# Folding the low part of the edge scale into the gathered message rows, and the row-scaling pipeline across Scalar, Vector and Tensor engines for the aggregation phase

A Trainium2 kernel in raw Bass, reviewed for correctness before it was run.

## The reference

~~~python
import numpy as np
import jax
import jax.numpy as jnp
def _softmax(x, axis=-1):
    return jax.nn.softmax(x, axis=axis)
def _gelu(x):
    return jax.nn.gelu(x, approximate=True)
def _silu(x):
    return jax.nn.silu(x)
def _sigmoid(x):
    return jax.nn.sigmoid(x)
def _layernorm(x, axis=-1, eps=1e-05):
    m = jnp.mean(x, axis=axis, keepdims=True)
    v = jnp.var(x, axis=axis, keepdims=True)
    return (x - m) / jnp.sqrt(v + eps)
def _scatter_add(tgt, idx, src, axis=0):
    return tgt.at[idx].add(src)
def _segment_sum(src, seg, n):
    return jax.ops.segment_sum(src, seg, n)
kernel_name = 'mk_gnn_ffn_d1_gnn_r8_6c62c5'
def setup_inputs(seed: int=0):
    np.random.seed(seed)
    _w = jnp.asarray
    def _rec_inputs():
        import jax
        import jax.numpy as jnp
        _gk = jax.random.key(seed)
        x = -6.415e-05 + 1 * jax.random.normal(jax.random.fold_in(_gk, 1), (1250, 1024), jnp.float32)
        src = jax.random.randint(jax.random.fold_in(_gk, 2), (20000,), 0, 1250, jnp.int32)
        dst = jnp.minimum((1250 * jax.random.uniform(jax.random.fold_in(_gk, 3), (20000,)) ** 2.0).astype(jnp.int32), 9999)
        _o = jnp.argsort(dst, stable=True)
        src = src[_o]
        dst = dst[_o]
        edge_type_8 = jax.random.randint(jax.random.fold_in(_gk, 12), (20000,), 0, 8, jnp.int32)
        return (x, src, dst, edge_type_8)
    x, src, dst, edge_type_8 = _rec_inputs()
    def _L0_gnn_setup():
        import jax, jax.numpy as jnp
        import numpy as np
        N, D, R, E = (1250, 1024, 8, 10000)
        def _rgcn(x, edge_index, edge_type, weight, root, bias):
            src, dst = (edge_index[0], edge_index[1])
            msgs = x[src]
            out = x @ root + bias
            n = x.shape[0]
            for r in range(weight.shape[0]):
                mask = (edge_type == r).astype(x.dtype)
                sums = jax.ops.segment_sum(msgs * mask[:, None], dst, num_segments=n)
                cnt = jax.ops.segment_sum(mask, dst, num_segments=n)
                mean = sums / jnp.maximum(cnt, 1.0)[:, None]
                out = out + mean @ weight[r]
            return out
        key = jax.random.key(seed)
        ks = jax.random.split(key, 8)
        s = 1.0 / np.sqrt(D)
        x = jax.random.normal(ks[0], (N, D), dtype=jnp.float32)
        edge_index = jax.random.randint(ks[1], (2, E), 0, N, dtype=jnp.int64)
        edge_type = jax.random.randint(ks[2], (E,), 0, R, dtype=jnp.int64)
        weight = jax.random.normal(ks[3], (R, D, D), dtype=jnp.float32) * s
        root = jax.random.normal(ks[4], (D, D), dtype=jnp.float32) * s
        bias = jnp.zeros((D,), dtype=jnp.float32)
        w_gate = jax.random.normal(ks[5], (2 * D, D), dtype=jnp.float32) * (1.0 / np.sqrt(2 * D))
        b_gate = jnp.zeros((D,), dtype=jnp.float32)
        return {'x': x, 'edge_index': edge_index, 'edge_type': edge_type, 'weight': weight, 'root': root, 'bias': bias, 'w_gate': w_gate, 'b_gate': b_gate}
    _L0_gnn_all = _L0_gnn_setup()
    _L0_gnn_in = {k: v for k, v in _L0_gnn_all.items() if k in ('weight', 'root', 'bias', 'w_gate', 'b_gate')}
    del _L0_gnn_all
    def _L0_ffn_setup():
        import jax, jax.numpy as jnp
        import numpy as np
        import math
        E = 16
        TOP_K = 2
        D = 1024
        F = 512
        SH = 256
        key = jax.random.key(seed)
        ks = jax.random.split(key, 10)
        s = lambda k, shape, fan: jax.random.normal(k, shape, jnp.float32) / np.sqrt(fan)
        return {'x': jax.random.normal(ks[0], (32, 256, D), jnp.float32), 'gate_w': s(ks[1], (E, D), D), 'up_w': s(ks[2], (E, F, D), D), 'up_b': s(ks[3], (E, F), D), 'gw': s(ks[4], (E, F, D), D), 'gb': s(ks[5], (E, F), D), 'down_w': s(ks[6], (E, D, F), F), 'down_b': s(ks[7], (E, D), F), 'sh_gate_w': s(ks[8], (SH, D), D), 'sh_up_w': s(ks[9], (SH, D), D), 'sh_down_w': s(jax.random.fold_in(key, 11), (D, SH), SH)}
    _L0_ffn_all = _L0_ffn_setup()
    _L0_ffn_in = {k: v for k, v in _L0_ffn_all.items() if k in ('gate_w', 'up_w', 'up_b', 'gw', 'gb', 'down_w', 'down_b', 'sh_gate_w', 'sh_up_w', 'sh_down_w')}
    del _L0_ffn_all
    return {'x': x, 'src': src, 'dst': dst, 'edge_type_8': edge_type_8, 'L0_gnn_weight': _L0_gnn_in['weight'], 'L0_gnn_root': _L0_gnn_in['root'], 'L0_gnn_bias': _L0_gnn_in['bias'], 'L0_gnn_w_gate': _L0_gnn_in['w_gate'], 'L0_gnn_b_gate': _L0_gnn_in['b_gate'], 'L0_ffn_gate_w': _L0_ffn_in['gate_w'], 'L0_ffn_up_w': _L0_ffn_in['up_w'], 'L0_ffn_up_b': _L0_ffn_in['up_b'], 'L0_ffn_gw': _L0_ffn_in['gw'], 'L0_ffn_gb': _L0_ffn_in['gb'], 'L0_ffn_down_w': _L0_ffn_in['down_w'], 'L0_ffn_down_b': _L0_ffn_in['down_b'], 'L0_ffn_sh_gate_w': _L0_ffn_in['sh_gate_w'], 'L0_ffn_sh_up_w': _L0_ffn_in['sh_up_w'], 'L0_ffn_sh_down_w': _L0_ffn_in['sh_down_w']}
def reference(x, src, dst, edge_type_8, L0_gnn_weight, L0_gnn_root, L0_gnn_bias, L0_gnn_w_gate, L0_gnn_b_gate, L0_ffn_gate_w, L0_ffn_up_w, L0_ffn_up_b, L0_ffn_gw, L0_ffn_gb, L0_ffn_down_w, L0_ffn_down_b, L0_ffn_sh_gate_w, L0_ffn_sh_up_w, L0_ffn_sh_down_w):
    import jax
    import jax.numpy as jnp
    def _L0_gnn_ref(x, edge_index, edge_type, weight, root, bias, w_gate, b_gate):
        import jax, jax.numpy as jnp
        import numpy as np
        N, D, R, E = (1250, 1024, 8, 10000)
        def _rgcn(x, edge_index, edge_type, weight, root, bias):
            src, dst = (edge_index[0], edge_index[1])
            msgs = x[src]
            out = x @ root + bias
            n = x.shape[0]
            for r in range(weight.shape[0]):
                mask = (edge_type == r).astype(x.dtype)
                sums = jax.ops.segment_sum(msgs * mask[:, None], dst, num_segments=n)
                cnt = jax.ops.segment_sum(mask, dst, num_segments=n)
                mean = sums / jnp.maximum(cnt, 1.0)[:, None]
                out = out + mean @ weight[r]
            return out
        u = _rgcn(x, edge_index, edge_type, weight, root, bias)
        z = jnp.concatenate([u, x], axis=1) @ w_gate + b_gate
        h = jnp.tanh(u) * z + x * (1.0 - z)
        return h
    def _L0_ffn_ref(x, gate_w, up_w, up_b, gw, gb, down_w, down_b, sh_gate_w, sh_up_w, sh_down_w):
        import jax, jax.numpy as jnp
        import numpy as np
        import math
        E = 16
        TOP_K = 2
        D = 1024
        F = 512
        SH = 256
        B, S, Dm = x.shape
        h = x.reshape(-1, Dm)
        T = h.shape[0]
        scores = jax.nn.sigmoid(h @ gate_w.T)
        cap = math.ceil(T / E * TOP_K)
        topk_score, topk_ids = jax.lax.top_k(scores.T, cap)
        xin = h[topk_ids]
        up = jnp.einsum('ecd,efd->ecf', xin, up_w) + up_b[:, None, :]
        g = jnp.einsum('ecd,efd->ecf', xin, gw) + gb[:, None, :]
        eo = jax.nn.silu(g) * up
        eo = jnp.einsum('ecf,edf->ecd', eo, down_w) + down_b[:, None, :]
        flat = (eo * topk_score[..., None]).reshape(-1, Dm)
        out = jnp.zeros_like(h).at[topk_ids.reshape(-1)].add(flat)
        out = out.reshape(B, S, Dm)
        shared = jax.nn.silu(jnp.einsum('bsd,fd->bsf', x, sh_gate_w)) * jnp.einsum('bsd,fd->bsf', x, sh_up_w)
        shared = jnp.einsum('bsf,df->bsd', shared, sh_down_w)
        return out + shared
    edge_index = jnp.stack([src, dst])
    x = x + _L0_gnn_ref(_layernorm(x, axis=-1), edge_index, edge_type_8, L0_gnn_weight, L0_gnn_root, L0_gnn_bias, L0_gnn_w_gate, L0_gnn_b_gate)
    x = x + _L0_ffn_ref(_layernorm(x, axis=-1)[None], L0_ffn_gate_w, L0_ffn_up_w, L0_ffn_up_b, L0_ffn_gw, L0_ffn_gb, L0_ffn_down_w, L0_ffn_down_b, L0_ffn_sh_gate_w, L0_ffn_sh_up_w, L0_ffn_sh_down_w)[0]
    return x
_drawn_inputs = setup_inputs
def setup_inputs(seed=0):
    import zlib
    import numpy as np
    out = dict(_drawn_inputs(seed))
    spreads = {'L0_gnn_bias': (0.0, 0.1), 'L0_gnn_b_gate': (0.0, 0.1)}
    factors = {'L0_ffn_up_b': 8.0, 'L0_ffn_gb': 7.76, 'L0_ffn_down_b': 3.391}
    for name, (base, spread) in spreads.items():
        noise = np.random.default_rng([zlib.crc32(name.encode()), seed]).standard_normal(out[name].shape)
        drawn = base * np.exp(spread * noise) if base else spread * noise
        out[name] = jnp.asarray(drawn.astype(out[name].dtype))
    for name, factor in factors.items():
        out[name] = (out[name] * factor).astype(out[name].dtype)
    return out
~~~

## The kernel before

This version passed the check below.

Parts that the change does not touch are left out, as marked.

~~~python
import concourse.bass as bass
from concourse import mybir
from contextlib import ExitStack
FP32 = mybir.dt.float32
FP16 = mybir.dt.float16
I32 = mybir.dt.int32
U32 = mybir.dt.uint32
ALU = mybir.AluOpType
ACT = mybir.ActivationFunctionType
AX_X = mybir.AxisListType.X
P = 128
N = 1250
D = 1024
NT = -(-N // P)
NP = NT * P
LAST = N - (NT - 1) * P
KD = D // P
HALF = D // 2
R = 8
E = 20000
EPART = 125
ECOL = E // EPART
GROUP = 2 * P
NG = (E + NT * (GROUP - 1)) // GROUP
ST = 2 * NG
NX = 16
F = 512
KF = F // P
SH = 256
KS = SH // P
CAP = -(-2 * N // NX)
REST = CAP - P
TOP8 = -(-CAP // 8)
EPS = 1e-5
WSC = 64.0
SSC = 1024.0
HALVES = 2 * (R + 3)
M_ROOT, M_GX, M_GU = 2 * R, 2 * R + 2, 2 * R + 4
CW = 2
CPH = KD // CW
COUNT_MAT = 3
TQ = NP // 5
SUNITS = KS * (NP // TQ)
MARK = -1.0e30
def build(nc, x, src, dst, etype, wall, bias, b_gate, gate_wT, upT, up_b, gT, gb, downT, down_b,
          sgT, suT, sdT, out):
    ctx = ExitStack()
    with ctx:
        FIXED = 196608
        MEM = ctx.enter_context(nc.sbuf_tensor("mem", [P, (FIXED + 16128) // 2], FP16))
# ... lines 51 to 65 left out
        XT, ZX, ACC, WB, WST, RING = 0, 40960, 81920, 122880, 155648, 163840
# ... lines 67 to 90 left out
        ones16 = at(RING + 24832, [P], FP16)
        tot16 = at(RING + 25088, [16], FP16)
        tot = at(RING + 25120, [4, NT], FP32)
        toti = at(RING + 25280, [NT], I32)
        iota_g = at(RING + 25344, [NG], FP32, 1)
        gmapf = at(RING + 25696, [NG], FP32, 1)
        ones10 = at(RING + 26048, [NT], FP32)
        is_type = at(RING + 26112, [ST, R], FP16)
        cnt = at(RING + 28928, [NT * R], FP32)
        rinv = at(RING + 29248, [NT * R], FP32)
        gw32 = at(RING + 29568, [KD, NX], FP32)
        s_h16 = at(RING + 30080, [ST], FP16)
        up_pair = at(WST, [2, 2, D], FP16)
        uT = at(WST + 8192, [2, 2, KD, P], FP16)
        xt2 = at(WST + 16384, [2, D], FP32)
        xn2 = at(WST + 24576, [2, D], FP32)
        h_pair = at(WST + 32768, [2, 2, D], FP16)
        off = FIXED
        def fixed(shape, dt, parts=P):
            nonlocal off
            v = at(off, shape, dt, parts)
            n = 1
            for s in shape:
                n *= s
            off += (n * (2 if dt == FP16 else 4) + 31) // 32 * 32
            assert off <= FIXED + 16128
            return v
        rec = fixed([ST, 4], I32)
        dloc = fixed([ST], FP32)
        etf = fixed([ST], FP32)
        s_lo = etf
        s_all = fixed([ST], FP32)
        gmap = fixed([NG], I32, 1)
        iota16 = fixed([P], FP16)
        ident = fixed([P], FP16)
        ident32 = fixed([16], FP32, 16)
        stats = fixed([2, 2, 6], FP32)
        mv = fixed([NT, 2], FP32)
        nr_y = fixed([NT], FP32)
        nr_t = fixed([NT], FP32)
        rstd = fixed([NT], FP32)
        nmr = fixed([NT], FP32)
        mv2 = fixed([2], FP32)
        nr2 = fixed([4], FP32)
        ln2 = fixed([2, 2], FP32)
        gw = fixed([2, KD, NX], FP16)
        ub_s = fixed([NX, KF], FP32)
        gb_s = fixed([NX, KF], FP32)
        gbh = fixed([NX, KF], FP32)
        sco_e = fixed([2], FP32)
        SLOTS = off
        stile = fixed([8, 2, P], FP16)
        yst = fixed([2, 2, HALF], FP16)
        bgate = at(SLOTS + 4096, [D], FP32)
        sc = at(SLOTS, [NP], FP32, NX)
        top_v = at(SLOTS + 5120, [TOP8 * 8], FP32, NX)
        top_i = at(SLOTS + 5760, [TOP8 * 8], U32, NX)
        top_f = at(SLOTS + 6400, [2, TOP8 * 8], FP32, NX)
        idx = at(SLOTS + 7680, [2, NX], I32)
        sco = at(SLOTS + 7808, [2, NX], FP32)
        sc_work = at(FIXED, [NP], FP32, NX)
        EW1 = ACC + 2 * 3 * 4096 * 2
        EST = ACC + 2 * 2 * 3 * 4096 * 2
        ew = at(ACC, [2, 2, 3 * 4096], FP16)
# ... lines 155 to 169 left out
        PT = [ctx.enter_context(nc.psum_tensor(f"pt{i}", [P, D], FP16))[:, :] for i in range(2)]
        PU = [ctx.enter_context(nc.psum_tensor(f"pu{i}", [P, 512], FP32))[:, :] for i in range(2)]
        PG = [[ctx.enter_context(nc.psum_tensor(f"pg{i}{j}", [P, 512], FP32))[:, :] for j in range(2)] for i in range(2)]
        y_tab = nc.dram_tensor("y_tab", [R * NP, 2 * D], FP16, kind="Internal").ap()
        rec_tab = nc.dram_tensor("rec_tab", [P * ST, 4], I32, kind="Internal").ap()
        rinv_tab = nc.dram_tensor("rinv_tab", [NP * R, 1], FP32, kind="Internal").ap()
        h_tab = nc.dram_tensor("h_tab", [NP, 2 * D], FP16, kind="Internal").ap()
        sem = lambda name: ctx.enter_context(nc.semaphore(name))
        x_in = [sem(f"x_in{t}") for t in range(NT)]
        edges_in = sem("edges_in"); small_in = sem("small_in"); bias_in = sem("bias_in"); bgate_in = sem("bgate_in")
        consts = sem("consts"); dve = sem("dve"); pool_own = sem("pool_own")
        mv_set = sem("mv_set"); ln1_set = sem("ln1_set"); xn_hi = sem("xn_hi"); xn_lo = sem("xn_lo")
        xt_done = sem("xt_done"); xT_hi = sem("xT_hi"); xT_lo = sem("xT_lo"); gw_hi = sem("gw_hi"); gw_lo = sem("gw_lo")
        wst_in = [sem("wst_in0"), sem("wst_in1")]; w_hi = sem("w_hi"); w_lo = sem("w_lo")
        unit_done = sem("unit_done"); y_hi = sem("y_hi"); pu_free = [sem("pu_free0"), sem("pu_free1")]
        y_out = [sem("y_out0"), sem("y_out1")]
        tot_set = sem("tot_set"); prefix_done = sem("prefix_done"); pos_set = sem("pos_set")
        rec0_set = sem("rec0_set"); rec0_out = sem("rec0_out"); rec_out = sem("rec_out"); rec_in = sem("rec_in")
        st_set = sem("st_set"); grp_done = sem("grp_done"); pg_free = [sem("pg_free0"), sem("pg_free1")]
        tables_used = sem("tables_used"); rinv_set = sem("rinv_set"); rinv_out = sem("rinv_out"); s_in = sem("s_in")
        row_in = [sem(f"row_in{b}") for b in range(8)]
        acc_all = sem("acc_all")
        u_hi = sem("u_hi"); u_lo = sem("u_lo"); tu_done = sem("tu_done"); uT_set = sem("uT_set")
        x2_in = [sem("x2_in0"), sem("x2_in1")]; xn_set = sem("xn_set"); tanh_set = sem("tanh_set")
        xx_set = sem("xx_set"); d_set = sem("d_set"); mm_done = sem("mm_done"); z_set = sem("z_set")
        x1_set = sem("x1_set"); h_set = sem("h_set"); h_hi = sem("h_hi"); h_lo = sem("h_lo")
        th_done = sem("th_done"); hT_set = sem("hT_set"); h_out = [sem("h_out0"), sem("h_out1")]
        sc_done = sem("sc_done"); sc_set = sem("sc_set")
        est_in = [sem("est_in0"), sem("est_in1")]; sh_in = sem("sh_in"); stage_in = [sem(f"stage_in{b}") for b in range(4)]; est_hi = sem("est_hi"); est_lo = sem("est_lo")
        db_in = sem("db_in"); db_hi = sem("db_hi"); db_lo = sem("db_lo")
        su_done = sem("su_done"); su_t = sem("su_t"); su_a = sem("su_a"); su_p = sem("su_p"); est_sc = sem("est_sc"); db_sc = sem("db_sc"); sc_used = sem("sc_used"); tanh_sc = sem("tanh_sc"); sa_hi = sem("sa_hi"); sa_lo = sem("sa_lo")
        sd_done = sem("sd_done"); sd_t = sem("sd_t"); sd_set = sem("sd_set")
        top_set = sem("top_set"); topf_i = sem("topf_i"); topf_s = sem("topf_s"); topT_done = sem("topT_done"); idx_set = sem("idx_set")
# ... lines 203 to 228 left out
        def experts(eng, body):
# ... lines 230 to 234 left out
            for e in range(NX - 2, NX):
                body(e, e % 2, e // 2, e == NX - 1)
        def col(v, i):
            return v[:, i:i + 1] if isinstance(i, int) else v[:, bass.ds(i, 1)]
        def of_expert(v, e, j):
            return v[:, e, j:j + 1] if isinstance(e, int) else \
                v[:, bass.ds(e, 1), j:j + 1].rearrange("p a b -> p (a b)")
        PR = [pu.bitcast(FP16)[:, 0:KD * 32].rearrange("p (k c) -> p k c", k=KD) for pu in PU]
# ... lines 243 to 367 left out
        def _(pool):
# ... lines 369 to 441 left out
            def shared_unit(i):
# ... lines 443 to 449 left out
                g.tensor_tensor(out=sact[:, 1, c, n * TQ:(n + 1) * TQ], in0=t_[:, 1],
                                in1=sact[:, 0, c, n * TQ:(n + 1) * TQ], op=ALU.subtract).then_inc(sa_lo, 1)
            for i in range(SUNITS):
                shared_unit(i)
                if i < 6:
                    low(i)
            for i in range(2 * NT):
                t, h = divmod(i, 2)
                pool.wait_ge(sd_t, i + 1)
                a = zx[:, t, h * HALF:(h + 1) * HALF]
                g.tensor_tensor(out=a, in0=a, in1=sd_b[:, i % 2], op=ALU.add).then_inc(sd_set, 1)
            pool.wait_ge(h_out[0], 16 * NT // 2)
            pool.wait_ge(h_out[1], 16 * NT // 2)
# ... lines 463 to 465 left out
            def gather(e):
                if e >= 2:
                    pool.wait_ge(xgT_done, e - 1)
                for m, n in ((0, P), (1, REST)):
                    pool.indirect_dma_start(xg[0:n, e % 2, m].rearrange("p a n -> p (a n)"), None, h_tab,
                                            bass.IndirectOffsetOnAxis(idx[0:n, m, e:e + 1], 0)).then_inc(xg_in[e % 2], 16)
            gather(0)
            for e in range(NX):
# ... lines 474 to 481 left out
                for m, n in ((0, P), (1, REST)):
                    pool.indirect_dma_start(out, bass.IndirectOffsetOnAxis(idx[0:n, m, e:e + 1], 0),
                                            eo[0:n, e % 2, m], None, compute_op=ALU.add).then_inc(eo_out, 16)
            pool.wait_ge(eo_out, 32 * NX)
        @block.scalar
        def _(act):
            s = nc.scalar
            def split_n(n, ordinal, buf, q, b):
                act.wait_ge(wst_in[b], 16 * (ordinal + 1))
                ks = slice(q * CW, q * CW + CW) if isinstance(q, int) else bass.ds(q * CW, CW)
                s.activation(wb[:, buf, 0, ks, :], wst[:, b], ACT.Copy, scale=WSC).then_inc(w_hi, 1)
            def norm(t):
                if t % 2 == 0:
# ... lines 495 to 499 left out
                act.wait_ge(xn_set, t + 1)
                s.activation(xnp[:, t % 2, 0], xn32[:, t % 2], ACT.Copy).then_inc(xn_hi, 1)
            def evac_xT(t):
                act.wait_ge(xt_done, t + 1)
                s.activation(xT[:, 0, :, t * P:(t + 1) * P], PT[0].rearrange("p (k c) -> p k c", k=KD),
                             ACT.Copy).then_inc(xT_hi, 1)
            def evac_y(m, q, j):
                u = m * 10 + q * 2 + j
                act.wait_ge(unit_done, u + 1)
                wait(act, y_out[j], 16 * (m * 5 + q))
                s.activation(yst[:, j, 0], PU[j], ACT.Copy, scale=1.0 / WSC).then_inc(y_hi, 1)
            norm(0)
            for n in range(2):
# ... lines 513 to 516 left out
                split_n(n, n // 2, 0, n, n % 2)
            evac_xT(1)
            norm(2)
            for t in range(2, NT + 2):
                u = t - 2
                evac_y(0, u // 2, u % 2)
                if t < NT:
                    evac_xT(t)
                if t + 1 < NT:
                    norm(t + 1)
                if t % 2 and u // 2 < CPH:
                    split_n(None, 2 + u // 4, 1, u // 2, u // 2 % 2)
            def body(mat, evac, halves=(0, 1)):
                for h in halves:
                    m = mat * 2 + h
                    def pair(q, qq, b):
                        if evac:
                            evac_y(m, q, 0)
                            evac_y(m, q, 1)
                        else:
                            act.wait_ge(unit_done, m * 10 + q * 2 + 2)
                        if b is not None and not (isinstance(m, int) and m + 1 >= HALVES):
                            split_n(None, (m + 1) * 2 + qq, (h + 1) % 2, q, b)
                    with act.Fori(0, 2) as qq:
                        for b in range(2):
                            pair(qq * 2 + b, qq, b)
                    pair(4, 2, None)
            body(0, True, (1,))
            with act.Fori(1, R) as mat:
                body(mat, True)
            body(R, False)
            body(R + 1, False)
            act.wait_ge(unit_done, (M_GU) * 10)
            for n in range(21 * CPH, 22 * CPH):
                split_n(n, n // 2, 1, n % CPH, n % 2)
            act.wait_ge(acc_all, 1)
            def step(s_, j, half):
                if there(s_ + 1):
                    act.wait_ge(tu_done, s_ + 2)
                    wait(act, mm_done, s_)
                    for a in range(2):
                        ins = s.activation(uT[:, 1 - j, a], PT[a].rearrange("p (k c) -> p k c", k=KD), ACT.Copy)
                    ins.then_inc(uT_set, 1)
                if there(s_ + 2):
                    wait(act, tu_done, s_ + 1)
                    s.activation(up_pair[:, j, 0], row(acc, s_ + 2), ACT.Copy).then_inc(u_hi, 1)
                if there(s_ + 1):
                    t = s_ + 1
# ... lines 565 to 567 left out
                    s.activation(xn2[:, 1 - j], xt2[:, 1 - j], ACT.Identity, scale=col(rstd, t),
                                 bias=col(nmr, t)).then_inc(xn_set, 1)
                    act.wait_ge(u_lo, s_ + 2)
                    s.activation(row(acc, t), row(acc, t), ACT.Tanh).then_inc(tanh_set, 1)
# ... lines 572 to 577 left out
                if there(s_ - 1):
                    act.wait_ge(h_set, s_)
                    wait(act, th_done, s_ - 2)
                    wait(act, h_out[1 - j], (half + (j - 1)) * 16)
                    s.activation(h_pair[:, 1 - j, 0], row(acc, s_ - 1), ACT.Copy).then_inc(h_hi, 1)
            steps(act, step, -2, NT)
            act.wait_ge(mm_done, NT)
            act.wait_ge(sh_in, 48)
            for c in range(3):
                s.activation(sw[:, 0, c, :], sh_stage[:, c], ACT.Copy, scale=WSC).then_inc(est_hi, 1)
            steps(act, step, NT)
            def high(c):
                if c == 0:
                    act.wait_ge(est_lo, 3)
                act.wait_ge(est_in[c % 2], (c // 2 + 1) * 16)
                s.activation(est[:, c % 2], est[:, c % 2], ACT.Copy, scale=WSC).then_inc(est_sc, 1)
                act.wait_ge(est_sc, c + 1)
                s.activation(ew[:, 0, 0, c * 2048:(c + 1) * 2048], est[:, c % 2], ACT.Copy).then_inc(est_hi, 1)
            act.wait_ge(db_in, 16)
            s.activation(db32, db32, ACT.Copy, scale=WSC).then_inc(db_sc, 1)
            act.wait_ge(db_sc, 1)
            s.activation(db[:, 0], db32, ACT.Copy).then_inc(db_hi, 1)
            act.wait_ge(sc_used, 1)
            s.activation(sc[:, 0:N], sc[:, 0:N], ACT.Tanh, scale=0.5).then_inc(tanh_sc, 1)
            act.wait_ge(tanh_sc, 1)
            s.activation(sc[:, 0:N], sc[:, 0:N], ACT.Identity, bias=1.0).then_inc(sig_set, 1)
            for i in range(SUNITS):
# ... lines 605 to 607 left out
                t_ = s_t[:, i % 2]
                s.activation(t_[:, 0], g_[:, 0:TQ], ACT.Tanh, scale=0.5 / WSC).then_inc(su_t, 1)
                s.activation(t_[:, 1], g_[:, 0:TQ], ACT.Copy, scale=0.5 / WSC).then_inc(su_t, 1)
                s.activation(t_[:, 2], u_[:, 0:TQ], ACT.Copy, scale=1.0 / WSC).then_inc(su_t, 1)
                act.wait_ge(su_t, 3 * i + 1)
                s.activation(t_[:, 0], t_[:, 0], ACT.Identity, bias=1.0).then_inc(su_p, 1)
# ... lines 614 to 616 left out
                c, n = divmod(i, NP // TQ)
                s.activation(sact[:, 0, c, n * TQ:(n + 1) * TQ], t_[:, 1], ACT.Copy).then_inc(sa_hi, 1)
            act.wait_ge(sa_lo, SUNITS)
            for i in range(2 * NT):
                act.wait_ge(sd_done, i + 1)
                wait(act, sd_set, i - 1)
                s.activation(sd_b[:, i % 2], PU[i % 2], ACT.Copy, scale=1.0 / WSC).then_inc(sd_t, 1)
            act.wait_ge(top_set, 1)
            s.activation(top_f[:, 1], top_v, ACT.Tanh, scale=0.5).then_inc(topf_s, 1)
            act.wait_ge(mask_set, 1)
            act.wait_ge(sd_t, 2 * NT)
            act.wait_ge(sd_set, 2 * NT)
            s.activation(smask[:, 0], sc_work, ACT.Copy).then_inc(mask_hi, 1)
            def evac_xg(e, par):
                act.wait_ge(xgT_done, e + 1)
                s.activation(xgT[:, par, 0, :, 0:P], PT[0].rearrange("p (k c) -> p k c", k=KD), ACT.Copy)
                s.activation(xgT[:, par, 0, :, P:CAP], PR[0][:, :, 0:REST], ACT.Copy).then_inc(xgT_hi, 1)
            def expert(e, par, half, last):
                def gate_up(j):
# ... lines 636 to 643 left out
                def a_high(j):
                    act.wait_ge(a_set, e * 4 + (j + 1))
                    s.activation(a_pair[:, par, 0, j, 0:CAP], a_t[:, j % 2, 3, 0:CAP], ACT.Copy).then_inc(a_hi, 1)
                def next_w(c):
                    if last:
# ... lines 649 to 652 left out
                    s.activation(ew[:, 1 - par, 0, c * 2048:(c + 1) * 2048], stage[(c + 2 * par) % 4], ACT.Copy,
                                 scale=WSC).then_inc(est_hi, 1)
                s.activation(sco_e[:, par:par + 1], col(sco[:, 0], e), ACT.Copy).then_inc(sco_set, 1)
                for j in range(4):
                    gate_up(j)
# ... lines 658 to 663 left out
                for h in range(2):
# ... lines 665 to 667 left out
                    s.activation(eo[:, par, 0, h * HALF:(h + 1) * HALF], PG[1][h], ACT.Copy,
                                 scale=sco_e[:, par:par + 1]).then_inc(dn_a, 1)
                next_w(5)
            act.wait_ge(idx_set, 4)
# ... lines 672 to 675 left out
        def _(pe):
# ... lines 677 to 683 left out
                return ins
            def unit(m, h, q, j):
                pe.wait_ge(w_hi, m * CPH + CPH)
                pe.wait_ge(w_lo, m * CPH + CPH)
                pe.wait_ge(pu_free[j], m * 5 + q + 1)
                first = (q * 2 + j) * P
                product(PU[j], lambda a, k: cols(xT[:, a, k, :], first, P),
                        lambda b, k: wb[:, h, b, k, :], KD).then_inc(unit_done, 1)
            def count_group(Q, i, base):
                pe.wait_ge(st_set, Q * 4 + i + 1)
                pe.wait_ge(pg_free[i % 2], Q * 2 + (i // 2 + 1))
                for s in range(2):
                    ins = mm(PG[i % 2][0][:, 0:R], stile[:, i * 2 + s, 0], cols_t(is_type, Q * 8 + i * 2 + s),
                             start=s == 0, stop=s == 1)
                ins.then_inc(grp_done, 1)
            def cols_t(v, T):
                return v[:, T, :] if isinstance(T, int) else v[:, bass.ds(T, 1), :].rearrange("p a n -> p (a n)")
            def sum_group(Q, i, base):
                pe.wait_ge(st_set, Q * 4 + (NG + i + 1))
                pe.wait_ge(pg_free[i % 2], Q * 2 + (NG // 2 + i // 2 + 1))
                for s in range(2):
                    pe.wait_ge(row_in[i * 2 + s], Q * 16 + 16)
                for h in range(2):
                    for s in range(2):
                        b = i * 2 + s
                        for a, c in ((0, 0), (0, 1), (1, 0)):
                            ins = mm(PG[i % 2][h], stile[:, b, a], ring[:, b, c, h * HALF:(h + 1) * HALF],
                                     start=s == 0 and (a, c) == (0, 0), stop=s == 1 and (a, c) == (1, 0))
                ins.then_inc(grp_done, 1)
            def body(mat, group=None, m0=0, halves=(0, 1)):
                for h in halves:
                    m = mat * 2 + h
                    def pair(q):
                        for j in range(2):
                            unit(m, h, q, j)
                            if group:
                                for i in (2 * j, 2 * j + 1):
                                    group((m - m0) * 5 + q, i, None)
                    with pe.Fori(0, 2) as qq:
                        for b in range(2):
# ... lines 724 to 815 left out
            for i in range(2 * NT):
                t, h = divmod(i, 2)
                wait(pe, sd_t, i - 1)
                product(PU[i % 2], lambda a, k: sact[:, a, k, t * P:(t + 1) * P],
                        lambda b, k: sw[:, b, 2, k * D + h * HALF:k * D + (h + 1) * HALF], KS).then_inc(sd_done, 1)
            pe.wait_ge(topf_i, 1)
            pe.wait_ge(topf_s, 1)
# ... lines 823 to 831 left out
            for i in range(2 * NT):
                t, h = divmod(i, 2)
                wait(pe, base_set, i - 1)
                product(PU[i % 2], lambda a, k: smask[:, a, t * P:(t + 1) * P],
                        lambda b, k: db[:, b, h * HALF:(h + 1) * HALF], 1).then_inc(base_done, 1)
            def transpose_rows(e, par, half):
                pe.wait_ge(xg_in[par], half * 32 + 32)
# ... lines 839 to 876 left out
                    pe.wait_ge(dn_a, e * 2 + (h + 1))
                    down(1, REST, h, KF).then_inc(dn_done, 1)
            pe.wait_ge(base_set, 2 * NT)
            pe.wait_ge(idx_set, 4)
            transpose_rows(0, 0, 0)
            experts(pe, expert)
        @block.vector
        def _(dve_):
            v = nc.vector
            link = chain(dve_, dve)
            for bank in (*pu_free, *pg_free):
                dve_.sem_inc(bank, 1)
            def newton(link, y, t, ve, var):
                link(v.tensor_scalar(ve, var, EPS, None, ALU.add))
                link(v.tensor_single_scalar(t.bitcast(I32), ve.bitcast(I32), 1, op=ALU.arith_shift_right))
                link(v.tensor_scalar(y.bitcast(I32), t.bitcast(I32), -1.0, float(0x5F3759DF), ALU.mult, ALU.add))
                for _ in range(3):
                    link(v.tensor_tensor(t, y, y, ALU.mult))
                    link(v.scalar_tensor_tensor(out=t, in0=t, scalar=-0.5, in1=ve, op0=ALU.mult, op1=ALU.mult))
                    link(v.scalar_tensor_tensor(out=y, in0=t, scalar=1.5, in1=y, op0=ALU.add, op1=ALU.mult))
            def split(m1, buf, q, b, ordinal):
                dve_.wait_ge(w_hi, m1 * CPH + q + 1)
                ks = slice(q * CW, q * CW + CW) if isinstance(q, int) else bass.ds(q * CW, CW)
                v.scalar_tensor_tensor(out=wb[:, buf, 1, ks, :], in0=wst[:, b], scalar=WSC, in1=wb[:, buf, 0, ks, :],
                                       op0=ALU.mult, op1=ALU.subtract).then_inc(w_lo, 1)
            def x_stats(t):
                dve_.wait_ge(x_in[t], 16)
# ... lines 904 to 911 left out
            def norm_low(t):
                dve_.wait_ge(xn_hi, t + 1)
                wait(dve_, xt_done, t - 1)
                v.tensor_tensor(xnp[:, t % 2, 1], xn32[:, t % 2], xnp[:, t % 2, 0], ALU.subtract).then_inc(xn_lo, 1)
            def evac_xT(t):
                dve_.wait_ge(xt_done, t + 1)
                v.tensor_copy(xT[:, 1, :, t * P:(t + 1) * P],
                              PT[1].rearrange("p (k c) -> p k c", k=KD)).then_inc(xT_lo, 1)
            def evac_y(m, t, j):
                dve_.wait_ge(y_hi, m * 10 + t + 1)
                v.scalar_tensor_tensor(out=yst[:, j, 1], in0=PU[j], scalar=1.0 / WSC, in1=yst[:, j, 0],
                                       op0=ALU.mult, op1=ALU.subtract).then_inc(pu_free[j], 1)
            def edge_keys():
                dve_.wait_ge(edges_in, 48)
# ... lines 926 to 958 left out
            def edge_rows():
# ... lines 960 to 962 left out
                link(v.tensor_single_scalar(e_tile, e_pos, 7, op=ALU.arith_shift_right))
                v.scalar_tensor_tensor(out=e_row, in0=e_lane, scalar=float(ST), in1=e_tile,
                                       op0=ALU.mult, op1=ALU.add).then_inc(pos_set, 1)
            def edge_groups():
                link(v.tensor_scalar(gmapf, iota_g, tot[0:1, 1, 0:1], None, ALU.is_ge))
                for k in range(1, NT):
                    link(v.scalar_tensor_tensor(out=gmapf, in0=iota_g, scalar=tot[0:1, 1, k:k + 1], in1=gmapf,
                                                op0=ALU.is_ge, op1=ALU.add))
                link(v.tensor_scalar(gmap, gmapf, float(NT - 1), None, ALU.min))
            def count_tiles(Q, i):
                wait(dve_, grp_done, (Q - 1) * 4 + i + 1)
                for s in range(2):
                    ins = v.tensor_scalar(stile[:, i * 2 + s, 0], iota16, col(dloc, Q * 8 + i * 2 + s), None, ALU.is_equal)
                ins.then_inc(st_set, 1)
            def sum_tiles(Q, i):
                if not (isinstance(Q, int) and Q == 0):
                    dve_.wait_ge(grp_done, (Q - 1) * 4 + (NG + i + 1))
                for s in range(2):
                    T = Q * 8 + i * 2 + s
                    v.tensor_scalar(stile[:, i * 2 + s, 0], iota16, col(dloc, T), col(s_all, T), ALU.is_equal, ALU.mult)
                    ins = v.tensor_scalar(stile[:, i * 2 + s, 1], iota16, col(dloc, T), col(s_lo, T), ALU.is_equal, ALU.mult)
                ins.then_inc(st_set, 1)
            def tile_of(Q, i):
                g_ = Q * 4 + i
                return v.value_load(gmap[0:1, g_:g_ + 1] if isinstance(g_, int) else gmap[0:1, bass.ds(g_, 1)],
                                    min_val=0, max_val=NT - 1)
            def count_add(Q, i):
                dve_.wait_ge(grp_done, Q * 4 + i + 1)
                dve_.wait_ge(pg_free[(i - 1) % 2], Q * 2 + ((i + 1) // 2 + 1))
                d = tile_of(Q, i)
                c = cnt[:, bass.ds(d * R, R)]
                v.tensor_tensor(c, PG[i % 2][0][:, 0:R], c, ALU.add).then_inc(pg_free[i % 2], 1)
            def sum_add(Q, i):
                dve_.wait_ge(grp_done, Q * 4 + (NG + i + 1))
                dve_.wait_ge(pg_free[(i - 1) % 2], Q * 2 + (NG // 2 + (i + 1) // 2 + 1))
# ... lines 998 to 1052 left out
            link(v.tensor_scalar(gw[:, 0], gw32, WSC, None, ALU.mult))
            v.scalar_tensor_tensor(out=gw[:, 1], in0=gw32, scalar=WSC, in1=gw[:, 0], op0=ALU.mult, op1=ALU.subtract).then_inc(gw_lo, 1)
            v.tensor_scalar(gbh, gb_s, 0.5, None, ALU.mult).then_inc(gw_lo, 1)
            def body(mat, kind, group=None, tiles=None, m0=0):
                for h in range(2):
                    m = mat * 2 + h
                    def unit(q, j):
# ... lines 1060 to 1062 left out
                        elif kind == "root":
                            dve_.wait_ge(unit_done, m * 10 + t + 1)
                            dve_.wait_ge(pg_free[1], ((m - m0) * 5 + q) * 2 + (NG // 2 + j + 1))
                            a = half_row(acc, t, h)
                            v.scalar_tensor_tensor(out=a, in0=PU[j], scalar=1.0 / WSC, in1=a,
                                                   op0=ALU.mult, op1=ALU.add).then_inc(pu_free[j], 1)
                            dve_.wait_ge(pu_free[j], m * 5 + q + 2)
                        else:
                            dve_.wait_ge(unit_done, m * 10 + t + 1)
                            v.scalar_tensor_tensor(out=half_row(zx, t, h), in0=PU[j], scalar=1.0 / WSC,
                                                   in1=bgate[:, h * HALF:(h + 1) * HALF],
                                                   op0=ALU.mult, op1=ALU.add).then_inc(pu_free[j], 1)
                    def pair(q, qq, b):
                        for j in range(2):
                            unit(q, j)
                            if group:
                                for i in (2 * j, 2 * j + 1):
                                    group((m - m0) * 5 + q, i)
                                    tiles((m - m0) * 5 + q + 1, i)
                        if b is not None and not (isinstance(m, int) and m + 1 >= HALVES):
                            split(m + 1, (h + 1) % 2, q, b, None)
                    with dve_.Fori(0, 2) as qq:
                        for b in range(2):
                            pair(qq * 2 + b, qq, b)
                    pair(4, 2, None)
            def tail(group, tiles, beside=None):
                for Q in (20, 21):
                    for i in range(4):
                        group(Q, i)
                        if Q == 20:
                            tiles(21, i)
                        if beside and i % 2 == 0:
                            beside((Q - 20) * 2 + i // 2)
            with dve_.Fori(1, COUNT_MAT) as mat:
                body(mat, "y")
            dve_.wait_ge(rec_in, 16)
            v.memset(cnt, 0.0)
            v.tensor_copy(dloc, rec[:, :, 1])
            link(v.tensor_copy(etf, rec[:, :, 2]))
            for r in range(R):
                last = v.tensor_scalar(is_type[:, :, r], etf, float(r), None, ALU.is_equal)
            link(last)
            for i in range(4):
                count_tiles(0, i)
            with dve_.Fori(COUNT_MAT, COUNT_MAT + 2) as mat:
                body(mat, "y", count_add, count_tiles, COUNT_MAT * 2)
            tail(count_add, count_tiles)
            dve_.wait_ge(pg_free[0], NG // 2 + 1)
            dve_.wait_ge(pg_free[1], NG // 2 + 1)
            link(v.tensor_scalar(cnt, cnt, 1.0, None, ALU.max))
            link(v.reciprocal(rinv, cnt))
            v.tensor_scalar(rinv, rinv, SSC, None, ALU.mult).then_inc(rinv_set, 1)
            with dve_.Fori(COUNT_MAT + 2, R) as mat:
                body(mat, "y")
            dve_.wait_ge(s_in, 16 * ST)
            link(v.tensor_copy(s_h16, s_all))
            link(v.tensor_tensor(s_lo, s_all, s_h16, ALU.subtract))
            v.memset(s_h16, 0.0).then_inc(tables_used, 1)
            dve_.wait_ge(bgate_in, 16)
            dve_.wait_ge(bias_in, 16 * NT)
            for i in range(4):
                sum_tiles(0, i)
            body(R, "root", sum_add, sum_tiles, 2 * R)
            body(R + 1, "gx", sum_add, sum_tiles, 2 * R)
            tail(sum_add, sum_tiles, lambda i: split(HALVES - 1, 1, i, i % 2, None))
            dve_.wait_ge(pg_free[0], NG + 1)
            dve_.wait_ge(pg_free[1], NG + 1)
            dve_.wait_ge(w_lo, HALVES * CPH)
            dve_.sem_inc(acc_all, 1)
            GATE_LINKS = 3 + 3 + 9 + 1
            def step(s, j, half):
                if there(s - 2):
                    dve_.wait_ge(sc_done, s - 1)
                    c = cols(sc, (s - 2) * P, P)
                    v.tensor_scalar(c, PU[0][0:NX, 0:P], 1.0 / WSC, 17.0, ALU.mult, ALU.min).then_inc(sc_set, 1)
                if there(s):
# ... lines 1139 to 1148 left out
                    dve_.wait_ge(xx_set, s + 1)
                    v.tensor_tensor(row(zx, s), row(acc, s), xt2[:, j], ALU.add).then_inc(x1_set, 1)
                    dve_.wait_ge(x1_set, s + 1)
                    for h in range(2):
# ... lines 1153 to 1158 left out
                    v.tensor_scalar(row(acc, s), row(zx, s), ln2[:, j, 0:1], ln2[:, j, 1:2],
                                    ALU.mult, ALU.add).then_inc(h_set, 1)
                    assert gate.count[0] == GATE_LINKS
            steps(dve_, step, -2, NT + 1)
            for c in range(3):
                dve_.wait_ge(est_hi, c + 1)
                v.scalar_tensor_tensor(out=sw[:, 1, c, :], in0=sh_stage[:, c], scalar=WSC, in1=sw[:, 0, c, :],
                                       op0=ALU.mult, op1=ALU.subtract).then_inc(est_lo, 1)
            steps(dve_, step, NT + 1)
            dve_.wait_ge(sc_set, NT)
# ... lines 1169 to 1188 left out
            v.scalar_tensor_tensor(out=sc_work[:, 0:N], in0=sc_work[:, 0:N], scalar=MARK, in1=sc[:, 0:N],
                                   op0=ALU.is_equal, op1=ALU.mult).then_inc(mask_set, 1)
            dve_.wait_ge(topT_done, 1)
            for m, n in ((0, P), (1, REST)):
                v.tensor_copy(idx[0:n, m], PG[1][0][0:n, m * NX:(m + 1) * NX]).then_inc(idx_set, 1)
                v.tensor_scalar(sco[0:n, m], PG[1][0][0:n, 32 + m * NX:32 + (m + 1) * NX], 1.0, 0.5 / WSC,
                                ALU.add, ALU.mult).then_inc(idx_set, 1)
            dve_.wait_ge(mask_hi, 1)
            dve_.wait_ge(mask_set, 1)
            v.tensor_tensor(smask[:, 1], sc_work, smask[:, 0], ALU.subtract).then_inc(mask_lo, 1)
            dve_.wait_ge(sd_set, 2 * NT)
            for i in range(2 * NT):
                dve_.wait_ge(base_done, i + 1)
                a = half_row(zx, i // 2, i % 2)
                v.scalar_tensor_tensor(out=a, in0=PU[i % 2], scalar=0.5 / WSC, in1=a,
                                       op0=ALU.mult, op1=ALU.add).then_inc(base_set, 1)
            def evac_xg(e, par):
                dve_.wait_ge(xgT_done, e + 1)
# ... lines 1207 to 1248 left out
def kernel(**inputs):
# ... lines 1250 to 1276 left out
    aps = {n: nc.dram_tensor("in_" + n, a.shape, mybir.dt.from_np(a.dtype), kind="ExternalInput").ap()
           for n, a in arrays.items()}
    out = nc.dram_tensor("out", (N, D), FP32, kind="ExternalOutput").ap()
# ... lines 1280 to 1283 left out
~~~

## The change

The edge aggregation formed S_hi·y_hi + S_hi·y_lo + S_lo·y_hi, three matmuls per row tile and half. The change folds the low part of the scale into the gathered row as y_lo + (s_lo/s_hi)·y_hi, so two matmuls and one scaled one-hot tile suffice. ScalarE scales each half row of y_hi into a two-slot buffer `row_t`, and VectorE adds it into the low half of the ring slot. `rel8_set`, `row_scaled` and `row_set` pace the two engines, and TensorE waits on `row_set` instead of on the gathers.

~~~diff
--- before.py
+++ after.py
@@ -99,8 +99,9 @@
         cnt = at(RING + 28928, [NT * R], FP32)
         rinv = at(RING + 29248, [NT * R], FP32)
         gw32 = at(RING + 29568, [KD, NX], FP32)
         s_h16 = at(RING + 30080, [ST], FP16)
+        s_rec = at(RING + 30432, [ST], FP32)
         up_pair = at(WST, [2, 2, D], FP16)
         uT = at(WST + 8192, [2, 2, KD, P], FP16)
         xt2 = at(WST + 16384, [2, D], FP32)
         xn2 = at(WST + 24576, [2, D], FP32)
@@ -117,9 +118,9 @@
             return v
         rec = fixed([ST, 4], I32)
         dloc = fixed([ST], FP32)
         etf = fixed([ST], FP32)
-        s_lo = etf
+        s_rel = etf
         s_all = fixed([ST], FP32)
         gmap = fixed([NG], I32, 1)
         iota16 = fixed([P], FP16)
         ident = fixed([P], FP16)
@@ -137,10 +138,12 @@
         ub_s = fixed([NX, KF], FP32)
         gb_s = fixed([NX, KF], FP32)
         gbh = fixed([NX, KF], FP32)
         sco_e = fixed([2], FP32)
+        rel8 = fixed([2, 8], FP32)
         SLOTS = off
-        stile = fixed([8, 2, P], FP16)
+        stile = fixed([8, P], FP16)
+        row_t = fixed([2, HALF], FP16)
         yst = fixed([2, 2, HALF], FP16)
         bgate = at(SLOTS + 4096, [D], FP32)
         sc = at(SLOTS, [NP], FP32, NX)
         top_v = at(SLOTS + 5120, [TOP8 * 8], FP32, NX)
@@ -186,8 +189,9 @@
         tot_set = sem("tot_set"); prefix_done = sem("prefix_done"); pos_set = sem("pos_set")
         rec0_set = sem("rec0_set"); rec0_out = sem("rec0_out"); rec_out = sem("rec_out"); rec_in = sem("rec_in")
         st_set = sem("st_set"); grp_done = sem("grp_done"); pg_free = [sem("pg_free0"), sem("pg_free1")]
         tables_used = sem("tables_used"); rinv_set = sem("rinv_set"); rinv_out = sem("rinv_out"); s_in = sem("s_in")
+        rel8_set = sem("rel8_set"); row_scaled = sem("row_scaled"); row_set = sem("row_set")
         row_in = [sem(f"row_in{b}") for b in range(8)]
         acc_all = sem("acc_all")
         u_hi = sem("u_hi"); u_lo = sem("u_lo"); tu_done = sem("tu_done"); uT_set = sem("uT_set")
         x2_in = [sem("x2_in0"), sem("x2_in1")]; xn_set = sem("xn_set"); tanh_set = sem("tanh_set")
@@ -525,28 +529,57 @@
                 if t + 1 < NT:
                     norm(t + 1)
                 if t % 2 and u // 2 < CPH:
                     split_n(None, 2 + u // 4, 1, u // 2, u // 2 % 2)
+            def rel_columns(Q, par):
+                v_ = s_rel[:, Q * 8:Q * 8 + 8] if isinstance(Q, int) else s_rel[:, bass.ds(Q * 8, 8)]
+                s.activation(rel8[:, par], v_, ACT.Copy).then_inc(rel8_set, 1)
+            def scale_rows(Q, par, i):
+                act.wait_ge(rel8_set, Q + 1)
+                for st in range(2):
+                    b = i * 2 + st
+                    act.wait_ge(row_in[b], Q * 16 + 16)
+                    for h in range(2):
+                        act.wait_ge(row_set, Q * 16 + (b * 2 + h + 1))
+                        s.activation(row_t[:, h], ring[:, b, 0, h * HALF:(h + 1) * HALF], ACT.Copy,
+                                     scale=rel8[:, par, b:b + 1]).then_inc(row_scaled, 1)
             def body(mat, evac, halves=(0, 1)):
                 for h in halves:
                     m = mat * 2 + h
                     def pair(q, qq, b):
                         if evac:
                             evac_y(m, q, 0)
                             evac_y(m, q, 1)
                         else:
-                            act.wait_ge(unit_done, m * 10 + q * 2 + 2)
+                            Q = (m - 2 * R) * 5 + q
+                            par = (h + (b or 0)) % 2
+                            scale_rows(Q, par, 2)
+                            scale_rows(Q, par, 3)
+                            rel_columns(Q + 1, 1 - par)
+                            act.wait_ge(unit_done, m * 10 + q * 2 + 1)
                         if b is not None and not (isinstance(m, int) and m + 1 >= HALVES):
                             split_n(None, (m + 1) * 2 + qq, (h + 1) % 2, q, b)
+                        if not evac:
+                            scale_rows(Q + 1, 1 - par, 0)
+                            scale_rows(Q + 1, 1 - par, 1)
                     with act.Fori(0, 2) as qq:
                         for b in range(2):
                             pair(qq * 2 + b, qq, b)
                     pair(4, 2, None)
             body(0, True, (1,))
             with act.Fori(1, R) as mat:
                 body(mat, True)
+            act.wait_ge(tables_used, 1)
+            rel_columns(0, 0)
+            scale_rows(0, 0, 0)
+            scale_rows(0, 0, 1)
             body(R, False)
             body(R + 1, False)
+            scale_rows(20, 0, 2)
+            scale_rows(20, 0, 3)
+            rel_columns(21, 1)
+            for i in range(4):
+                scale_rows(21, 1, i)
             act.wait_ge(unit_done, (M_GU) * 10)
             for n in range(21 * CPH, 22 * CPH):
                 split_n(n, n // 2, 1, n % CPH, n % 2)
             act.wait_ge(acc_all, 1)
@@ -692,24 +725,23 @@
             def count_group(Q, i, base):
                 pe.wait_ge(st_set, Q * 4 + i + 1)
                 pe.wait_ge(pg_free[i % 2], Q * 2 + (i // 2 + 1))
                 for s in range(2):
-                    ins = mm(PG[i % 2][0][:, 0:R], stile[:, i * 2 + s, 0], cols_t(is_type, Q * 8 + i * 2 + s),
+                    ins = mm(PG[i % 2][0][:, 0:R], stile[:, i * 2 + s], cols_t(is_type, Q * 8 + i * 2 + s),
                              start=s == 0, stop=s == 1)
                 ins.then_inc(grp_done, 1)
             def cols_t(v, T):
                 return v[:, T, :] if isinstance(T, int) else v[:, bass.ds(T, 1), :].rearrange("p a n -> p (a n)")
             def sum_group(Q, i, base):
                 pe.wait_ge(st_set, Q * 4 + (NG + i + 1))
                 pe.wait_ge(pg_free[i % 2], Q * 2 + (NG // 2 + i // 2 + 1))
-                for s in range(2):
-                    pe.wait_ge(row_in[i * 2 + s], Q * 16 + 16)
+                pe.wait_ge(row_set, Q * 16 + (i * 4 + 6))
                 for h in range(2):
                     for s in range(2):
                         b = i * 2 + s
-                        for a, c in ((0, 0), (0, 1), (1, 0)):
-                            ins = mm(PG[i % 2][h], stile[:, b, a], ring[:, b, c, h * HALF:(h + 1) * HALF],
-                                     start=s == 0 and (a, c) == (0, 0), stop=s == 1 and (a, c) == (1, 0))
+                        for c in range(2):
+                            ins = mm(PG[i % 2][h], stile[:, b], ring[:, b, c, h * HALF:(h + 1) * HALF],
+                                     start=s == 0 and c == 0, stop=s == 1 and c == 1)
                 ins.then_inc(grp_done, 1)
             def body(mat, group=None, m0=0, halves=(0, 1)):
                 for h in halves:
                     m = mat * 2 + h
@@ -885,8 +917,9 @@
             v = nc.vector
             link = chain(dve_, dve)
             for bank in (*pu_free, *pg_free):
                 dve_.sem_inc(bank, 1)
+            dve_.sem_inc(row_set, 2)
             def newton(link, y, t, ve, var):
                 link(v.tensor_scalar(ve, var, EPS, None, ALU.add))
                 link(v.tensor_single_scalar(t.bitcast(I32), ve.bitcast(I32), 1, op=ALU.arith_shift_right))
                 link(v.tensor_scalar(y.bitcast(I32), t.bitcast(I32), -1.0, float(0x5F3759DF), ALU.mult, ALU.add))
@@ -971,18 +1004,29 @@
                 link(v.tensor_scalar(gmap, gmapf, float(NT - 1), None, ALU.min))
             def count_tiles(Q, i):
                 wait(dve_, grp_done, (Q - 1) * 4 + i + 1)
                 for s in range(2):
-                    ins = v.tensor_scalar(stile[:, i * 2 + s, 0], iota16, col(dloc, Q * 8 + i * 2 + s), None, ALU.is_equal)
+                    ins = v.tensor_scalar(stile[:, i * 2 + s], iota16, col(dloc, Q * 8 + i * 2 + s), None, ALU.is_equal)
                 ins.then_inc(st_set, 1)
             def sum_tiles(Q, i):
                 if not (isinstance(Q, int) and Q == 0):
                     dve_.wait_ge(grp_done, (Q - 1) * 4 + (NG + i + 1))
                 for s in range(2):
                     T = Q * 8 + i * 2 + s
-                    v.tensor_scalar(stile[:, i * 2 + s, 0], iota16, col(dloc, T), col(s_all, T), ALU.is_equal, ALU.mult)
-                    ins = v.tensor_scalar(stile[:, i * 2 + s, 1], iota16, col(dloc, T), col(s_lo, T), ALU.is_equal, ALU.mult)
+                    ins = v.tensor_scalar(stile[:, i * 2 + s], iota16, col(dloc, T), col(s_all, T), ALU.is_equal, ALU.mult)
                 ins.then_inc(st_set, 1)
+            def add_rows(Q, i):
+                for s in range(2):
+                    b = i * 2 + s
+                    for h in range(2):
+                        dve_.wait_ge(row_scaled, Q * 16 + (b * 2 + h + 1))
+                        low = ring[:, b, 1, h * HALF:(h + 1) * HALF]
+                        v.tensor_tensor(low, low, row_t[:, h], ALU.add).then_inc(row_set, 1)
+            def next_rows(Q, i):
+                if i < 2:
+                    add_rows(Q, i + 2)
+                else:
+                    add_rows(Q + 1, i - 2)
             def tile_of(Q, i):
                 g_ = Q * 4 + i
                 return v.value_load(gmap[0:1, g_:g_ + 1] if isinstance(g_, int) else gmap[0:1, bass.ds(g_, 1)],
                                     min_val=0, max_val=NT - 1)
@@ -1078,8 +1122,10 @@
                             if group:
                                 for i in (2 * j, 2 * j + 1):
                                     group((m - m0) * 5 + q, i)
                                     tiles((m - m0) * 5 + q + 1, i)
+                                    if kind != "y":
+                                        next_rows((m - m0) * 5 + q, i)
                         if b is not None and not (isinstance(m, int) and m + 1 >= HALVES):
                             split(m + 1, (h + 1) % 2, q, b, None)
                     with dve_.Fori(0, 2) as qq:
                         for b in range(2):
@@ -1090,8 +1136,10 @@
                     for i in range(4):
                         group(Q, i)
                         if Q == 20:
                             tiles(21, i)
+                        if beside and (Q == 20 or i < 2):
+                            next_rows(Q, i)
                         if beside and i % 2 == 0:
                             beside((Q - 20) * 2 + i // 2)
             with dve_.Fori(1, COUNT_MAT) as mat:
                 body(mat, "y")
@@ -1115,14 +1163,18 @@
             with dve_.Fori(COUNT_MAT + 2, R) as mat:
                 body(mat, "y")
             dve_.wait_ge(s_in, 16 * ST)
             link(v.tensor_copy(s_h16, s_all))
-            link(v.tensor_tensor(s_lo, s_all, s_h16, ALU.subtract))
+            link(v.reciprocal(s_rec, s_h16))
+            link(v.tensor_tensor(s_rel, s_all, s_h16, ALU.subtract))
+            link(v.tensor_tensor(s_rel, s_rel, s_rec, ALU.mult))
             v.memset(s_h16, 0.0).then_inc(tables_used, 1)
             dve_.wait_ge(bgate_in, 16)
             dve_.wait_ge(bias_in, 16 * NT)
             for i in range(4):
                 sum_tiles(0, i)
+            add_rows(0, 0)
+            add_rows(0, 1)
             body(R, "root", sum_add, sum_tiles, 2 * R)
             body(R + 1, "gx", sum_add, sum_tiles, 2 * R)
             tail(sum_add, sum_tiles, lambda i: split(HALVES - 1, 1, i, i % 2, None))
             dve_.wait_ge(pg_free[0], NG + 1)
~~~

## The check

The check is the build for the chip, then a run in the instruction-level simulator with its race detector on. The run must end, and the outputs must be finite and agree with the reference within bounds. The ways it can end:

A. it passes
B. a data race: two accesses to the same memory (SBUF, PSUM or DRAM) that nothing orders, a PSUM bank conflict among them
C. a semaphore race: a wait that different increments can meet, or an increment or clear that is not ordered with a wait and can change what the wait sees
D. deadlock or hang: instructions wait on each other for ever, whether the build finds the cycle, the simulator stops, or the run times out
E. NaN or inf turns up in an output or on the way
F. wrong values: finite, but they differ from the reference by more than the check allows
G. a read of memory that was never written or still holds another tile's data, or an access out of bounds
H. the build refuses the kernel: no space, an operand or instruction that the hardware rules do not allow, or a check of the builder such as low-precision accumulation
I. the chip stops the program with an error

## The review, before the run

**Space.** ST is 176. `s_rec` takes 704 bytes from RING+30432, directly after `s_h16`, and stays inside the 32768-byte ring. `stile` shrinks by 2048 bytes and `row_t` takes 2048, so `yst` and `bgate` still coincide. `rel8` adds 64 bytes, which brings `off` to about 15968 of the 16128 allowed. Safe as far as the shown lines go.

**Scale tables.** `s_rec` and `s_rel` are written under `link` before the memset that raises `tables_used`. ScalarE waits for `tables_used` before `rel_columns(0, 0)`. Every `rinv` entry is 1024/max(cnt, 1), so `s_h16` should not be zero for real edges. The padding records are not shown, but the default index presumably points at a written table row. `stile` still rounds `s_all` to fp16, which equals `s_h16`. The correction is at most about 2^-11 of y_hi, so fp16 holds it.

**`rel8` parity.** Q = (m-16)·5+q has parity (h+q)%2, and `par` is the same. `rel_columns` runs for Q = 0 through 21, and `scale_rows(Q)` waits for Q+1. Safe.

**`row_t` and ring.** Item k = 16Q+2b+h. ScalarE waits for `row_set` ≥ k+1 with two initial credits, so item k-2, the last user of that slot, has been added. TensorE waits for 16Q+4i+6, which covers all four items of its group. The `row_in` wait moved to ScalarE reaches TensorE through `row_scaled` and `row_set`. Safe.

**`unit_done` threshold lowered from +2 to +1.** `split_n` overwrites the weight buffer of half m-1. Any count above 10m proves that half is finished. Safe.

**Steady state, Q = 0..19.** VectorE runs `add_rows(Q,2)`, `(Q,3)`, `(Q+1,0)`, `(Q+1,1)`, and only then `split`. ScalarE issues `split_n` for that pair before `scale_rows(Q+1, …)`. The VectorE split therefore always finds its `w_hi` already on the way. No cycle.

**The tail.** This is the place that deserves the least trust. ScalarE's order after `body(R + 1, False)` is:
- `scale_rows(20, 0, 2)`, `scale_rows(20, 0, 3)` and `rel_columns(21, 1)`;
- four `scale_rows(21, 1, i)`;
- only then the loop `for n in range(21 * CPH, 22 * CPH)` with `split_n`.

VectorE's order in `tail` for Q = 20, i = 0 is:
- `group(20, 0)` and `tiles(21, 0)`;
- `next_rows(20, 0)`, which is `add_rows(20, 2)`;
- `beside(0)`, which is `split(HALVES - 1, 1, 0, 0, None)`.

That split executes `dve_.wait_ge(w_hi, m1 * CPH + q + 1)`, which is 21·4+0+1 = 85.

Count `w_hi`. There are four chunks per half, and `body(R + 1)` splits halves 19 and 20. It therefore stands at 21·4 = 84 when the bodies end. Increment 85 can come only from the `split_n` loop behind all the row scaling. The ordinals `n // 2` starting at 42 agree with this count.

Count `row_set`. VectorE has added 8 items before the bodies, 320 in the twenty pairs and 4 in `add_rows(20, 2)`, which makes 332. With the two credits `row_set` is 334. ScalarE passes items 332 and 333, which need 333 and 334. It then reaches Q = 20, b = 7, h = 0 and waits for 320+14+1 = 335.

The add that would give 335 is the first one of `add_rows(20, 3)`. VectorE issues it at i = 1, behind `beside(0)`. VectorE waits for ScalarE's `split_n`, ScalarE waits for VectorE's add, and nothing else increments either semaphore. TensorE can finish group (20, 1) but stops at group (20, 2) for lack of rows. The old ScalarE stream had no row work before these splits, so the interleaved `beside` calls were harmless there.

**Other candidates.** No earlier unordered pair showed up, and the PSUM groups keep one start and one stop per bank. The stall comes after the steady state, so a NaN from an unseen padding row could surface before it. That is unlikely.

A 3%, B 3%, C 1%, D 88%, E 2%, F 1%, G 1%, H 1%, I 0%.

Forecast: D

## The result

The version deadlocked.

~~~text
DeadlockException: Deadlock detected!
simulate(): machine quiescent with 9 timeline(s) still parked — deadlock:
  core 0 I-13732: parked on SemWait { wait: SyncWait { sync_type: semaphore, id: 146, ant_name: Some("pg_free1"), wait_mode: sem_ge_imm, wait_value: Some(86), wait_reg: None }, receive_overhead_ns: 12 }
  core 0 I-23640: parked on SemWait { wait: SyncWait { sync_type: semaphore, id: 128, ant_name: Some("w_hi"), wait_mode: sem_ge_imm, wait_value: Some(85), wait_reg: None }, receive_overhead_ns: 7 }
  core 0 I-23642: parked on DeviceAcquire { device: Engine { engine: DVE, component: WAIT_STAGE }, role: OTHER, parts: DeviceParts { mask: 65535, mode: 0 } }
  core 0 I-2400: parked on SemWait { wait: SyncWait { sync_type: semaphore, id: 144, ant_name: Some("grp_done"), wait_mode: sem_ge_imm, wait_value: Some(172), wait_reg: None }, receive_overhead_ns: 8 }
  core 0 I-4421: parked on SemWait { wait: SyncWait { sync_type: semaphore, id: 153, ant_name: Some("row_set"), wait_mode: sem_ge_imm, wait_value: Some(335), wait_reg: None }, receive_overhead_ns: 8 }
  core 0 I-4423: parked on DeviceAcquire { device: Engine { engine: Activation, component: WAIT_STAGE }, role: OTHER, parts: DeviceParts { mask: 65535, mode: 0 } }
  core 0 I-4424: parked on DeviceAcquire { device: Engine { engine: Activation, component: WAIT_STAGE }, role: OTHER, parts: DeviceParts { mask: 65535, mode: 0 } }
  core 0 I-4427: parked on DeviceAcquire { device: Engine { engine: Activation, component: WAIT_STAGE }, role: OTHER, parts: DeviceParts { mask: 65535, mode: 0 } }
  core 0 I-467: parked on SemWait { wait: SyncWait { sync_type: semaphore, id: 128, ant_name: Some("w_hi"), wait_mode: sem_ge_imm, wait_value: Some(85), wait_reg: None }, receive_overhead_ns: 0 }
  Core 0: DVE waits for ACT, ACT waits for DVE.
  The program has branches, so an instruction said to be still to come may never run.
  Core 0: DVE is stuck at I-23640 (TensorScalarPtr, kernel.py:933): w_hi (Sem128) is 84 and must be >= 85. ACT I-4471 (Activation, kernel.py:496) would add 1, but comes 28 instructions after I-4421, where ACT is stuck; 3 more instructions would add to it.
  Core 0: ACT is stuck at I-4421 (Activation, kernel.py:543): row_set (Sem153) is 334 and must be >= 335. DVE I-23672 (TensorTensor, kernel.py:1023) would add 1, but comes 11 instructions after I-23640, where DVE is stuck; 19 more instructions would add to it.
[cut]
~~~

## The repair

A later version passed the same check. Against the failing version:

~~~diff
--- before.py
+++ after.py
@@ -568,26 +568,28 @@
             body(0, True, (1,))
             with act.Fori(1, R) as mat:
                 body(mat, True)
             act.wait_ge(tables_used, 1)
             rel_columns(0, 0)
             scale_rows(0, 0, 0)
             scale_rows(0, 0, 1)
             body(R, False)
             body(R + 1, False)
-            scale_rows(20, 0, 2)
-            scale_rows(20, 0, 3)
-            rel_columns(21, 1)
-            for i in range(4):
-                scale_rows(21, 1, i)
-            act.wait_ge(unit_done, (M_GU) * 10)
-            for n in range(21 * CPH, 22 * CPH):
-                split_n(n, n // 2, 1, n % CPH, n % 2)
+            for i in range(6):
+                if i == 2:
+                    rel_columns(21, 1)
+                scale_rows(20 + (i + 2) // 4, (i + 2) // 4, (i + 2) % 4)
+                if i == 0:
+                    act.wait_ge(unit_done, M_GU * 10)
+                if i % 2 == 0:
+                    n = (HALVES - 1) * CPH + i // 2
+                    split_n(n, n // 2, 1, i // 2, n % 2)
+            split_n(n + 1, (n + 1) // 2, 1, CPH - 1, (n + 1) % 2)
             act.wait_ge(acc_all, 1)
             def step(s_, j, half):
                 if there(s_ + 1):
                     act.wait_ge(tu_done, s_ + 2)
                     wait(act, mm_done, s_)
                     for a in range(2):
                         ins = s.activation(uT[:, 1 - j, a], PT[a].rearrange("p (k c) -> p k c", k=KD), ACT.Copy)
                     ins.then_inc(uT_set, 1)
                 if there(s_ + 2):
~~~

## Why

The fault is an order mismatch between two in-order streams, in the part that drains the last groups after the main bodies.

VectorE, inside `tail` at Q = 20, i = 0, runs in this order:
- `next_rows(20, 0)`, which is `add_rows(20, 2)`;
- `beside(0)`, which is `split(HALVES - 1, 1, 0, 0, None)` and begins with `dve_.wait_ge(w_hi, m1 * CPH + q + 1)`, that is 21·4 + 0 + 1 = 85;
- only at i = 1, `add_rows(20, 3)`.

ScalarE, after `body(R + 1, False)`, runs in this order:
- `scale_rows(20, 0, 2)` and `scale_rows(20, 0, 3)`;
- `rel_columns(21, 1)` and four `scale_rows(21, 1, i)`;
- only then the loop `for n in range(21 * CPH, 22 * CPH):`, which holds the four `split_n` calls.

So VectorE has its wait on a split before the next adds, and ScalarE has its waits on adds before that split.

The counts give the tool's numbers.
- `w_hi`: halves 0 to 20 of four chunks each make 84. The 85th increment is the first `split_n` of the late loop.
- `row_set`: 2 credits, 8 adds before the bodies, 20 pairs of 16, and 4 in `add_rows(20, 2)` make 334.
- ScalarE needs 333 and 334 for row 6 of Q = 20. For row 7, half 0, it needs 16·20 + 7·2 + 0 + 1 = 335.

The tool reports exactly this: `w_hi (Sem128) is 84 and must be >= 85` on DVE, and `row_set (Sem153) is 334 and must be >= 335` on ACT. Its counts also fit. One increment of `w_hi` plus "3 more" is the four `split_n` calls. One add plus "19 more" is the 20 adds left in the tail.

ScalarE may run only two half rows ahead of VectorE, while 20 half rows stand between `scale_rows(20, 0, 2)` and the first late `split_n`. No timing could avoid the stall.

Some other parked lines follow from it. TensorE's group (20, 2) can run: it needs `row_set` 320 + 14 = 334 and `pg_free[0]` 86, and both are there. Group (20, 3) needs `pg_free[1]` at 86, which VectorE's `sum_add(20, 1)`, behind `beside(0)`, would supply. That fits the waiter on `pg_free1` for 86. The waiter on `grp_done` for 172, the completion of group (20, 3), and the second one on `w_hi` for 85 stand in code left out above.

The repair changes only the ScalarE drain. Its loop runs, in order:
- `scale_rows(20, 0, 2)`, then `split_n` 84;
- `scale_rows(20, 0, 3)`;
- `rel_columns(21, 1)`, `scale_rows(21, 1, 0)`, then `split_n` 85;
- `scale_rows(21, 1, 1)`;
- `scale_rows(21, 1, 2)`, then `split_n` 86;
- `scale_rows(21, 1, 3)`, then, after the loop, `split_n` 87.

That is VectorE's order of adds and splits, item for item. The deciding line is `if i % 2 == 0:` with its `split_n`. Chunk 84 now follows row 5 of Q = 20, so `w_hi` reaches 85 before ScalarE needs `row_set` at 333.

Having `act.wait_ge(unit_done, M_GU * 10)` still ahead of the first `split_n` keeps the old guard on the weight buffer. The `if i == 2:` line keeps `rel_columns(21, 1)` ahead of its first use. Neither breaks the cycle. No wait was weakened and no credit added, so the repair cures the cause, and that version passed the check.

The evidence does not settle whether the other changed parts were free of fault in the failing version, which stopped before any output. It shows only that they pass with the drain reordered.

## On a chip

The same stall would be expected on a chip, since each engine runs its own stream and neither increment can ever be reached. The Trainium skill's page "Debugging Trainium Hangs" names an unsatisfiable set of semaphore waits as a cause of kernel hangs, found there as an execution timeout. This rests on that page and on the code; a chip was not run.

## The review in hindsight

The forecast and the cause were right. The deciding step was to write out both engines' orders in the drain separately from the steady state, and to count: "It therefore stands at 21·4 = 84 when the bodies end" against the wait for 85, and "With the two credits `row_set` is 334" against the wait for 335. All four numbers appear in the tool's message.

One statement was wrong: "TensorE can finish group (20, 1) but stops at group (20, 2) for lack of rows." The wait `pe.wait_ge(row_set, Q * 16 + (i * 4 + 6))` asks for 320 + 14 = 334 there, which the review's own count had reached. `pg_free[0]` also stands at 1 + 44 + 41 = 86, which is enough. TensorE goes on to group (20, 3) and lacks `pg_free[1]`, where 1 + 44 + 40 = 85 meets a wait for 86. The slip did not touch the verdict, because TensorE is not part of the cycle.

## What to carry to other kernels

When a change adds a credit-limited handshake between two engines that already share another one, write the order of both handshakes in each engine's stream. Do it for the prologue, the loop and the drain separately: here the loop order was sound and only the drain differed. Then compare the number of items one engine must pass before its next increment of the old semaphore, beyond those the other engine serves before its wait for that increment, with the number of credits; here 20 half rows stood against a lead of two. The cure here was to interleave the two kinds of work in the same order on both sides.
